# A change to a kernel

A Trainium2 kernel in raw Bass. Each change is traced through the code before it is run; then its result is given, and at the end why.

## The inputs

The reference program's inputs, by name, type and shape:

~~~text
x: float32 [16, 128, 256]
ctx_2048: float32 [16, 128, 256]
mask_BxS2_if1: int32 [16, 128]
L0_attn_W_to_kv: float32 [64, 256]
L0_attn_W_compress: float32 [32, 64]
L0_attn_ln_gamma: float32 [32]
L0_attn_ln_beta: float32 [32]
L0_attn_W_q_comp: float32 [32, 32]
L0_attn_W_kv_comp: float32 [64, 32]
L0_attn_W_comp2lat: float32 [64, 32]
L0_attn_W_out_res: float32 [256, 64]
L0_attn_b_out_res: float32 [256]
L0_xattn_w_q: float32 [256, 256]
L0_xattn_w_k: float32 [64, 256]
L0_xattn_w_v: float32 [64, 256]
L0_xattn_w_o: float32 [256, 256]
L0_xattn_b_o: float32 [256]
L0_ffn_gate_weight: float32 [32, 256]
L0_ffn_gate_up_proj: float32 [32, 192, 256]
L0_ffn_down_proj: float32 [32, 256, 96]
~~~

## The kernel

This version passes the check below. Parts that the changes do not touch are left out, as marked.

~~~python
import itertools
import concourse.bass as bass
from concourse import mybir
from contextlib import ExitStack
NB, P, D = 16, 128, 256
KC = D // P
NE, NI, TOP = 32, 96, 8
SENT = 7
NG, HG, HD = 8, 4, 8
GD = NG * HD
DL, DC = 64, 32
QR = GD // 2
CR = 3 * QR
KR = CR + 1
# ... lines 15 to 18 left out
H = 64
VW = 66
NTOK = NB * P
SLOTS = NTOK // P
NFULL = NTOK * SENT // P
# ... lines 24 to 45 stand in the diff
AT = {
# ... lines 47 to 57 stand in the diff
           "po": 62.9, "g7": 64, "g8": 73.7, "g9": 74.2, "g10": 75.2, "g11": 75.4, "g12": 75.6, "g13": 75.8, "la1": 77.4 + (SEEN - 1) * PERIOD,
           "la2": 83 + (SEEN - 1) * PERIOD, "la3": 86.5 + (SEEN - 1) * PERIOD},
# ... lines 60 to 72 stand in the diff
    f32, f32r, bf16, i32 = mybir.dt.float32, mybir.dt.float32r, mybir.dt.bfloat16, mybir.dt.int32
    ALU, ACT, AX = mybir.AluOpType, mybir.ActivationFunctionType, mybir.AxisListType.X
    with ExitStack() as ctx:
        def sb(name, shape, dt=f32):
            return ctx.enter_context(nc.sbuf_tensor(name, shape, dt))
# ... lines 78 to 89 left out
        ident = con[:, 0:P]
# ... lines 91 to 102 left out
        diag, at0 = cob[:, at0:at0 + NE], at0 + NE
        ecol, eblk, erow, prow = (cob[:, at0 + n:at0 + n + 1] for n in range(4))
# ... lines 105 to 107 left out
        strict16, base16, ones16, ones = sb("strict16", [P, P], bf16), sb("base16", [P, NE], bf16), sb("ones16", [P, P], bf16), sb("ones", [P, P])
# ... lines 109 to 122 left out
        LN = ("ln1", "lnc", "ln2", "ln3")
        st = {n: two("st_" + n, [P, 6]) for n in LN}
# ... lines 125 to 138 left out
        KA_all = sb("KA", [P, 2 * NG * P], f32r)
        KA = [KA_all[:, p * NG * P:(p + 1) * NG * P].rearrange("p (g m) -> p g m", g=NG) for p in range(2)]
        va = two("va", [P, NG * (HD + 1) + 32])
# ... lines 142 to 146 left out
        VC = sb("VC", [P, 2, HG, P])
# ... lines 148 to 152 left out
        tot, rtot, ksum, rk = (one() for _ in range(4))
# ... lines 154 to 158 left out
        cc, jnk = sb("cc", [P, 3]), con[:, P:P + 5 * SLOTS].rearrange("p (n s) -> p n s", n=5)
        ge, oh = con[:, P + 5 * SLOTS:P + 5 * SLOTS + NLATE], sb("oh", [P, NLATE])
        begun, old, whole, low, nmine, excl, incl, v2, vr, taken = (one() for _ in range(10))
        NPICK = 2 * NLATE
        pick, pickp = sb("pick", [P, NPICK]), sb("pickp", [P, NE])
        found = pool_a[:, 8 * PITCH:8 * PITCH + NPICK]
# ... lines 165 to 171 stand in the diff
        def shared(n):
            return [flat[:, at:at + n] for at in (next(room) for _ in range(2))]
        dst_all = sb("dst_all", [P, 2 * NDST], i32)
        kjnk, ksl, dst = con[:, 3 * P - 4 * TOP:3 * P].rearrange("p (n k) -> p n k", n=4), two("ksl", [P, 2]), [dst_all[:, 2 * n:2 * n + 2] for n in range(NDST)]
        wjnk, wsl = con[:, 3 * P:3 * P + 4 * NE].rearrange("p (a e) -> p a e", a=4), two("wsl", [P, 2])
        th, av, hv = ([u.rearrange("p (j n) -> p j n", j=2) for u in shared(2 * NI)] for _ in range(3))
        xTb = [flat[:, at:at + 2 * D].rearrange("p (j d) -> p j d", j=2) for at in (1536, 2048)]
        yb = [flat[:, at:at + 2 * D].rearrange("p (j d) -> p j d", j=2) for at in (2560, 3072, 3584)] + [wq_sb[:, :, :], ctx_all[:, :].rearrange("p (j d) -> p j d", j=2), sb("yb5", [P, 2, D])[:, :, :]]
        hTb = [VC[0:NI, n, 0:2, :] for n in range(2)]
        spent = wgu_sb[:, :, :, :].rearrange("p k e n -> p (k e n)")
        NFIN = 5
        fin = [pool_a[:, 18 * D - SENT * D:]] + [u[:, 0:SENT * D].bitcast(f32) for u in (KA_all, Q2_all)] + [spent[:, n * SENT * D:(n + 1) * SENT * D] for n in range(2)]
        total = [wo_sb[:, 0, :], wo_sb[:, 1, :]] + [VC[:, n, 2:4, :].rearrange("p h n -> p (h n)") for n in range(2)]
        two_rows = NM[:, :, :].rearrange("p h n -> p (h n)")
        def place(b):
# ... lines 187 to 200 stand in the diff
                 "XT xtc gu th av bv hT hts Y yc w k dst fsum fadd").split()
        S = {n: ctx.enter_context(nc.semaphore("s_" + n)) for n in names}
        def several(name, n):
            S[name] = [ctx.enter_context(nc.semaphore(f"s_{name}{k}")) for k in range(n)]
        for name, n in (("x_in", 2), ("xT_in", 2), ("ctx_in", 2), ("sc", 2), ("bl", FEED), ("pr", FEED), ("fin", NFIN), ("out", 4)):
            several(name, n)
        def nth(name, b, k=1):
            return b * PER.get(name, 1) + k
# ... lines 209 to 217 left out
        def schedule(engine, steps):
            for step, b in ORDER[engine]:
                steps[step](b)
        @block.sync
        def _(sp):
# ... lines 223 to 258 left out
            def n3(b):
                if b == 1:
                    sp.wait_ge(S["pad"], 2)
                    sp.dma_start(rows[NE * REG * P:, :], pad[:, :]).then_inc(S["padded"], 16)
            def store(b):
                sp.wait_ge(S["fadd"], nth("fadd", b))
                sp.dma_start(out[b], total[b % 4]).then_inc(S["out"][b % 4], 16)
# ... lines 266 to 272 stand in the diff
            for q in range(NPAIR):
                if 2 * q == NA:
                    sp.wait_ge(S["lists"], 4)
                    sp.wait_ge(S["padded"], 16 * (NE + 1))
# ... lines 277 to 279 left out
                if q == 4:
                    sp.wait_ge(S["qT"], nth("qT", NB - 1, 2))
                if q >= FEED:
                    sp.wait_ge(S["XT"], nth("XT", q - FEED))
                    sp.wait_ge(S["w"], nth("w", q - FEED))
# ... lines 285 to 291 stand in the diff
                    store(FETCH[q - 11])
                    kept.append(FETCH[q - 11])
            for b in range(NB):
# ... lines 295 to 299 left out
        def _(pool):
            gp = nc.gpsimd
# ... lines 302 to 343 left out
            def r4(b):
                pool.wait_ge(S["xeps"], nth("xeps", b))
                inv_std("lnc", "mvc", "rsc", b, xeps[b % 2])
            def r7(b):
# ... lines 348 to 350 left out
            def r13(b):
                inv_std("ln2", "mv2", "rs2", b)
            def kL(b):
# ... lines 354 to 356 left out
                gp.tensor_copy(KL[0:MR, :].rearrange("p (g m) -> p g m", g=NG), KA[b % 2][0:MR, :, 0:H]).then_inc(S["kl"], 1)
            def r17(b):
# ... lines 359 to 362 left out
            def wo_(b):
                inv_std("ln3", "mv3", "rs3", b)
            def xT(b):
# ... lines 366 to 370 left out
                    gp.tensor_copy(pad[:, ROW - 1:ROW], tok8[:, NB:NB + 1]).then_inc(S["pad"], 1)
                gp.tensor_copy(rowb[b % 2][:, ROW - 1:ROW], tok8[:, b:b + 1]).then_inc(S["tokrow"], 1)
            def sc(k):
                def f(b):
                    if k == 0:
                        pool.wait_ge(S["tokrow"], nth("tokrow", b))
# ... lines 377 to 395 stand in the diff
            for dst, src in ((l_comp, wcompT), (l_tokv, wtokv)):
                act.dma_start(dst, src).then_inc(S["w_tok"], 16)
            def copy(o, i):
                return ac.activation(o, i, ACT.Copy)
            act.wait_ge(S["setup_p"], 1)
            copy(wc[:, :, :], V_PS[:, 0:KC * DC].rearrange("p (k c) -> p k c", k=KC)).then_inc(S["folded"], 1)
            def mk(_):
# ... lines 403 to 405 left out
            def r7(b):
                act.wait_ge(S["rsn"], nth("rsn", b))
                copy(v_sb[b % 2][:, 0:DC], R_PS[b % 2][:, 4 * DC:5 * DC]).then_inc(S["v_sb"], 1)
            def r8(b):
# ... lines 410 to 417 left out
            def r10(b):
                act.wait_ge(S["smax"], nth("smax", b))
                ac.activation(prob[b % 2][:, :], R_PS[b % 2][:, 0:P], ACT.Exp, bias=nmax[b % 2][:, :], accum_out=den[b % 2][:, :]).then_inc(S["p"], 1)
            def r11(b):
                act.wait_ge(S["pT"], nth("pT", b))
                copy(probT[b % 2][:, :], R_PS[b % 2][:, 0:P]).then_inc(S["pT_sb"], 1)
            def r12(b):
                act.wait_ge(S["oT"], nth("oT", b))
                copy(oT_sb[b % 2][0:DC + 1, :], R_PS[b % 2][0:DC + 1, 0:P]).then_inc(S["oT_sb"], 1)
            def r15(b):
                act.wait_ge(S["x1nT"], nth("x1nT", b))
                copy(x1nT[b % 2][:, :], R_PS[b % 2][:, 0:D]).then_inc(S["x1nT_sb"], 1)
            def r16(b):
# ... lines 431 to 434 left out
            def q_rows(hf):
                def f(b):
                    act.wait_ge(S["qT"], nth("qT", b, hf + 1))
                    if hf == 0 and b >= 2:
                        act.wait_ge(S["s"], nth("s", b - 2, 6))
                    copy(Q2[b % 2][0:CR, hf, :, :, :], R_PS[b % 2][0:CR, :].rearrange("p (h a n) -> p a h n", h=HG, a=2)).then_inc(S["Q2"], 1)
                return f
# ... lines 442 to 468 left out
            def s_(i):
                def f(b):
                    act.wait_ge(S["s"], nth("s", b, i + 1))
                    if b > 0 and i % 3 == 0:
                        act.wait_ge(S["pv"], nth("pv", b - 1, i // 3 + 1))
                    ac.activation(PT[:, i, :, :].rearrange("p h n -> p (h n)"), ring_bank(f"s{i}", b)[:, :], ACT.Exp,
                                  scale=float(HD) ** -0.5).then_inc(S["e"], 1)
                return f
            def pv(n):
                def f(b):
                    act.wait_ge(S["pv"], nth("pv", b, n + 1))
                    if b > 0:
                        act.wait_ge(S["vt"], nth("vt", b - 1, n + 1))
                    copy(VC[:, n, :, :].rearrange("p h n -> p (h n)"), V_PS[:, :]).then_inc(S["vc"], 1)
                return f
            def oT_(b):
                act.wait_ge(S["oT2"], nth("oT2", b))
                copy(oT2[b % 2][:, :], ring_bank("oT", b)[:, 0:D]).then_inc(S["oT2_sb"], 1)
            def xT(b):
                act.wait_ge(S["xT"], nth("xT", b))
                copy(xTs[b % 2][:, :], ring_bank("xT", b)[:, 0:D]).then_inc(S["xT_sb"], 1)
            def g1(b):
# ... lines 491 to 493 left out
                ac.activation(ev[b % 2][:, 0:NE], ring_bank("lg", b)[:, 0:NE], ACT.Exp, bias=nlmax[b % 2][:, :]).then_inc(S["eall"], 1)
            def xt(q):
                act.wait_ge(S["XT"], nth("XT", q))
# ... lines 497 to 505 stand in the diff
                    act.wait_ge(S["av"], nth("av", q - 2))
                ac.activation(th[q % 2], GU_PS[q % 2][:, 0:4 * NI].rearrange("p (j n) -> p j n", j=2)[:, :, 0:NI], ACT.Tanh, scale=0.5).then_inc(S["th"], 1)
            def hts(q):
# ... lines 509 to 515 stand in the diff
                    stored(act, q - FEED)
                copy(yb[q % FEED], Y_PS[q % 2][:, :].rearrange("p (j d) -> p j d", j=2)).then_inc(S["yc"], 1)
            def fetch(b):
                epoch = sum(last < b for last in EPOCH)
# ... lines 520 to 522 left out
                if 3 <= b < NB - 2:
                    act.wait_ge(S["fsum"], nth("fsum", b - 3, 4))
# ... lines 525 to 543 stand in the diff
        def _(dve):
            v = nc.vector
            def stats(ln, src, sm, b):
                v.bn_stats(st[ln][b % 2][:, :], src)
# ... lines 548 to 555 left out
            def mi(_):
# ... lines 557 to 569 left out
            def mk(_):
                dve.wait_ge(S["w_kv"], 2 * 16)
                v.tensor_scalar(padcol[:, :], mcol[:, :], 0.0, -BIG, ALU.is_equal, ALU.mult).then_inc(S["pc"], 1)
            def r1(b):
                dve.wait_ge(S["x_in"][b % 2], landed(b))
                stats("ln1", xin[b % 2][:, :], "mv1", b)
            def r4(b):
# ... lines 577 to 616 left out
                v.tensor_tensor(kN3[b % 2][:, :, 1, :], ring_bank("kv", b)[:, 0:GD].rearrange("p (f c) -> p f c", f=2),
                                kN3[b % 2][:, :, 0, :].bitcast(f32), ALU.subtract).then_inc(S["klo"], 1)
            def mx(u):
                pair, at = u % 3, KR + HG * (u // 3)
                def f(b):
                    if u == 0 and b == 0:
                        dve.wait_ge(S["setup_g"], 11)
                    dve.wait_ge(S["mx"], nth("mx", b, u + 1))
                    if u == 0 and b > 0:
                        dve.wait_ge(S["cT"], nth("cT", b - 1))
                    scores = ring_bank(f"mx{u}", b)[:, :]
                    if pair < 2:
                        last = v.tensor_reduce(NM[:, 2 + pair, at:at + HG], scores.rearrange("p (g m) -> p g m", g=HG), AX, ALU.max, negate=True)
                    else:
                        last = v.tensor_reduce(NM[:, 0:2, at:at + HG], scores.rearrange("p (a g m) -> p a g m", a=2, g=HG), AX, ALU.max, negate=True)
                    last.then_inc(S["rmax"], 1)
                return f
            def on(n):
                def f(b):
                    heads = ring_bank(f"vt{n}", b)[:, :].rearrange("p (h g d) -> p g h d", h=HG, g=4)
                    rd = rdx[b % 2][:, :].rearrange("p (n g h) -> p n g h", n=2, g=4)[:, n, :, :].unsqueeze(3)
                    dve.wait_ge(S["vt"], nth("vt", b, n + 1))
                    v.reciprocal(rd, heads[:, :, :, HD:HD + 1]).then_inc(S["rdx"], 1)
                    dve.wait_ge(S["rdx"], nth("rdx", b, n + 1))
                    v.tensor_tensor(o_nat[b % 2][:, n * P:(n + 1) * P].rearrange("p (g h d) -> p g h d", g=4, h=HG), heads[:, :, :, 0:HD],
                                    rd.to_broadcast([P, 4, HG, HD]), ALU.mult).then_inc(S["on"], 1)
                return f
            def wo_(b):
                dve.wait_ge(S["wo"], nth("wo", b))
                dve.wait_ge(S["x1b"], nth("x1b", b))
                v.tensor_tensor(x2[:, b, :], ring_bank("wo", b)[:, 0:D], x2[:, b, :], ALU.add).then_inc(S["x2"], 1)
                dve.wait_ge(S["x2"], nth("x2", b))
                stats("ln3", x2[:, b, :], "mv3", b)
            def n3(b):
# ... lines 651 to 654 left out
            def g1(b):
# ... lines 656 to 660 left out
                v.tensor_reduce(nlmax[b % 2][:, :], ring_bank("lg", b)[:, 0:NE], AX, ALU.max, negate=True).then_inc(S["nlmax"], 1)
            def g2(b):
# ... lines 663 to 668 left out
            def g3(b):
# ... lines 670 to 672 left out
            def g4(b):
# ... lines 674 to 677 left out
            def g5(b):
# ... lines 679 to 694 stand in the diff
                    by = 2 ** n
                    dve.wait_ge(S["cu"], nth("cu", b, n + 1))
                    v.tensor_tensor(cum[n + 1][:, TOP:], cum[n][:, TOP:], cum[n][:, TOP - by:2 * TOP - by], ALU.add).then_inc(S["cu"], 1)
                return f
            def g9(b):
# ... lines 700 to 703 left out
            def g10(b):
# ... lines 705 to 707 left out
            def g11(b):
                dve.wait_ge(S["e8k"], nth("e8k", b))
                v.match_replace(mr2[:, :], e8k[:, :], ev[b % 2][:, :], -9.0).then_inc(S["mr2"], 1)
            def g12(b):
                dve.wait_ge(S["mr2"], nth("mr2", b))
                v.scalar_tensor_tensor(ce0[:, :], mr2[:, 0:NE], -7.0, ev[b % 2][:, 0:NE], ALU.is_lt, ALU.mult).then_inc(S["ce0"], 1)
            def g13(b):
                dve.wait_ge(S["ce0"], nth("ce0", b))
                dve.wait_ge(S["rk"], nth("rk", b))
# ... lines 717 to 722 stand in the diff
                dve.wait_ge(S["p8"], nth("p8", b))
                v.tensor_scalar(idx[b % 2][:, :], rowb[b % 2][:, D + NE:D + NE + TOP], -1.0, None, ALU.add).then_inc(S["idx"], 1)
            def blocks_up_to(o, n, col):
                v.scalar_tensor_tensor(jnk[:, n, :], iota_s, cc[:, col:col + 1], ones[:, 0:SLOTS], ALU.is_le, ALU.mult, accum_out=o[:, :]).then_inc(S["grp"], 1)
            def chosen(n):
                v.tensor_scalar(ge[:, 0:n], iota_i[:, 0:n], excl[:, :], None, ALU.is_ge).then_inc(S["cums"], 1)
            def picked(n):
                v.tensor_scalar(pick[:, 0:n], oh[:, 0:n], ecol, None, ALU.mult).then_inc(S["pick"], 1)
                v.scalar_tensor_tensor(pick[:, n:2 * n], iota_i[:, 0:n], v2[:, :], oh[:, 0:n], ALU.add, ALU.mult).then_inc(S["pick"], 1)
# ... lines 732 to 734 left out
                v.tensor_scalar(tbl_i[:, NBLK + a:NBLK + a + n], f[:, n:2 * n], float(DUMMY), None, ALU.add).then_inc(S["lists"], 1)
                v.tensor_scalar(mine[:, a:a + n], f[:, n:2 * n], float(P), prow, ALU.mult, ALU.add).then_inc(S["lists"], 1)
            def la1(_):
                o = ring_bank("la1", 0)
                dve.wait_ge(S["tab"], 1)
                v.tensor_scalar(cc[:, 0:2], o[:, 0:2], float(P - 1), None, ALU.add).then_inc(S["grp"], 1)
                v.tensor_copy(cc[:, 2:3], o[:, 2:3]).then_inc(S["grp"], 1)
# ... lines 742 to 746 left out
                v.tensor_tensor(low[:, :], old[:, :], whole[:, :], ALU.min).then_inc(S["grp"], 1)
                dve.wait_ge(S["grp"], 6)
                v.scalar_tensor_tensor(nmine[:, :], begun[:, :], whole[:, :], low[:, :], ALU.min, ALU.subtract).then_inc(S["grp"], 1)
            def la2(_):
                dve.wait_ge(S["tab"], 2)
                v.tensor_copy(excl[:, :], ring_bank("la2", 0)[:, 0:1]).then_inc(S["cums"], 1)
                dve.wait_ge(S["cums"], 1)
                v.tensor_tensor(incl[:, :], excl[:, :], nmine[:, :], ALU.add).then_inc(S["cums"], 1)
                v.scalar_tensor_tensor(v2[:, :], old[:, :], eblk, excl[:, :], ALU.add, ALU.subtract).then_inc(S["cums"], 1)
                chosen(NA)
                dve.wait_ge(S["cums"], 4)
                v.scalar_tensor_tensor(oh[:, 0:NA], iota_i[:, 0:NA], incl[:, :], ge[:, 0:NA], ALU.is_lt, ALU.mult, accum_out=taken[:, :]).then_inc(S["cums"], 1)
                dve.wait_ge(S["cums"], 5)
                picked(NA)
# ... lines 761 to 790 stand in the diff
                    dve.wait_ge(S["grp"], 13)
                    v.tensor_tensor(incl[:, :], excl[:, :], nmine[:, :], ALU.add).then_inc(S["cums"], 1)
                    v.scalar_tensor_tensor(v2[:, :], low[:, :], eblk, excl[:, :], ALU.add, ALU.subtract).then_inc(S["cums"], 1)
                    chosen(NLATE)
                    dve.wait_ge(S["cums"], 9)
                    v.scalar_tensor_tensor(oh[:, :], iota_i[:, 0:NLATE], incl[:, :], ge[:, :], ALU.is_lt, ALU.mult).then_inc(S["cums"], 1)
                    dve.wait_ge(S["cums"], 10)
                    picked(NLATE)
                elif q == LATE[1]:
# ... lines 800 to 805 stand in the diff
                if q >= 2:
# ... lines 807 to 821 left out
            def ab(q):
                halves = GU_PS[q % 2][:, 0:4 * NI].rearrange("p (j n) -> p j n", j=2)
                dve.wait_ge(S["th"], nth("th", q))
                v.scalar_tensor_tensor(av[q % 2], th[q % 2], 1.0, halves[:, :, 0:NI], ALU.add, ALU.mult).then_inc(S["av"], 1)
                dve.wait_ge(S["av"], nth("av", q))
                dve.wait_ge(S["w"], nth("w", q))
                if q >= 2:
                    dve.wait_ge(S["hT"], nth("hT", q - 2))
                for j in range(2):
                    last = v.scalar_tensor_tensor(hv[q % 2][:, j, :], av[q % 2][:, j, :], wsl[q % 2][:, j:j + 1], halves[:, j, NI:2 * NI], ALU.mult, ALU.mult)
                last.then_inc(S["bv"], 1)
# ... lines 833 to 838 left out
            def other_sums(b):
# ... lines 840 to 843 left out
                v.tensor_tensor(total[b % 4], two_rows[:, 0:D], two_rows[:, D:], ALU.add).then_inc(S["fsum"], 1)
                dve.wait_ge(S["fsum"], nth("fsum", b, 3))
# ... lines 846 to 861 stand in the diff
                    first_sums(FETCH[q - 3])
                if q - 4 in FETCH:
                    other_sums(FETCH[q - 4])
                    summed.append(FETCH[q - 4])
# ... lines 866 to 870 left out
        def _(pe):
# ... lines 872 to 876 left out
            def halves(o, src):
                for k in range(KC):
                    last = t.transpose(o[:, k * P:(k + 1) * P], src[:, k * P:(k + 1) * P], ident)
                return last
            def product(o, xT, w):
                for k in range(KC):
# ... lines 883 to 888 stand in the diff
                    name, k = READ[step]
                    pe.wait_ge(S[name], nth(name, of, k))
                return RING[n % NRING]
            def r4(b):
# ... lines 893 to 901 left out
            def r6(b):
# ... lines 903 to 906 left out
            def r7(b):
# ... lines 908 to 911 left out
            def r8(b):
# ... lines 913 to 917 left out
            def r9(b):
# ... lines 919 to 921 left out
            def r11(b):
# ... lines 923 to 998 left out
            def s_(i):
                hf, kind = i // 3, i % 3
                def f(b):
                    o = ring(f"s{i}", b)
                    if i == 0:
                        pe.wait_ge(S["Q3c"], nth("Q3c", b))
                    if i == 2:
                        pe.wait_ge(S["kl"], nth("kl", b))
                    later = causTr[:, H:] if kind < 2 else causLr[:, :]
                    t.matmul(o[:, :].rearrange("p (a n) -> p a n", n=H), nident[:, :], later.unsqueeze(1).to_broadcast([P, 2 * HG, H]),
                             start=True, stop=False)
                    for u in range(2):
                        if kind < 2:
                            keys, queries = KA[b % 2][0:MR, HG * hf + 2 * kind + u, :], Q2[b % 2][0:MR, hf, 1, :, :]
                        else:
                            keys, queries = KL[0:MR, P * (2 * hf + u):P * (2 * hf + u + 1)], Q2[b % 2][0:MR, hf, 0, :, :]
                        last = t.matmul(o[:, 2 * P * u:2 * P * (u + 1)].rearrange("p (h n) -> p h n", h=HG), keys, queries, start=False, stop=u == 1)
                    last.then_inc(S["s"], 1)
                return f
# ... lines 1018 to 1060 left out
            def rk_(b):
# ... lines 1062 to 1071 left out
            def counts(o):
                t.matmul(o[:, 0:1], stack[:, NE:], ones16[:, 0:1], start=True, stop=True)
                return t.matmul(o[:, 1:2], stack[:, 0:4 * NE], ones16[:, 0:1], start=True, stop=True)
            def la1(_):
# ... lines 1076 to 1079 left out
            def la2(_):
# ... lines 1081 to 1083 left out
            def la3(_):
# ... lines 1085 to 1087 left out
            def T_(q):
                pe.wait_ge(S["bl"][q % FEED], 32 * (q // FEED + 1))
                if q >= 2:
                    pe.wait_ge(S["xtc"], nth("xtc", q - 2))
                for j in range(2):
# ... lines 1093 to 1121 stand in the diff
            def choose(q, j):
                i = 2 * q + j
                if i == NA:
                    pe.wait_ge(S["lists"], 4)
                expert[i] = pe.value_load(tbl_i[0:1, i:i + 1], min_val=0, max_val=NE - 1)
            def gu(q, j):
                i = 2 * q + j
                if j == 0:
                    pe.wait_ge(S["xtc"], nth("xtc", q))
                    if q >= 2:
                        pe.wait_ge(S["bv"], nth("bv", q - 2))
# ... lines 1133 to 1156 stand in the diff
                if q >= 2:
                    pe.wait_ge(S["yc"], nth("yc", q - 2))
                else:
                    vacated(2 + q)
                for j in range(2):
# ... lines 1162 to 1175 stand in the diff
                    T_(q + 2)
                if q + 1 < NPAIR:
                    gu(q + 1, 0)
                    choose(q + 1, 1)
                hT_(q)
# ... lines 1181 to 1186 stand in the diff
    c[:, 0:P] = np.eye(P)
# ... lines 1188 to 1193 left out
    at = 3 * P
# ... lines 1195 to 1255 left out
~~~

## The check

Each version is built for the chip and then run in the instruction-level simulator with its race detector on. The run must end, and the outputs must be finite and agree with the reference within bounds. A version can fail by a data race, a semaphore race, a deadlock, NaN or inf, wrong values, a read of memory that it has not written, or a refusal by the build. The simulator fills memory that was never written with NaN and refuses most reads of bytes that still belong to an earlier tile.

## Change 1, to the kernel above

~~~diff
--- before.py
+++ after.py
@@ -24,22 +24,22 @@
 NBLK = NFULL + NE
 NPAIR = NBLK // 2
 EPOCH = (5, 10, 13, 15)
-SEEN = EPOCH[2] + 1
-NA = 52
+SEEN = 13
+NA = 56
+EARLY = 5
 NLATE = NBLK - NA
 DUMMY = NE * (SLOTS + 1)
 REG = SLOTS + 1
 ROW = D + NE + TOP + 1
 PITCH = 304
 NRING = 5
-PADS_ACT = {q: (q - 1,) for q in range(1, 23)}
-PADS_SP = {q: (20 + q // 2,) for q in range(4, 24, 2)}
+PADS_ACT = {q: (q - 6,) for q in range(6, 21)}
+PADS_SP = {12: (15, 16), **{q: (q + 4,) for q in range(13, 28)}}
 DONE = [(max(NA + NE, SENT * (last + 1) + NE) + 1) // 2 for last in EPOCH]
-FETCH = {**{44 + 2 * b: b for b in range(6)}, **{57 + 2 * b: 6 + b for b in range(5)}, **{67 + 2 * b: 11 + b for b in range(3)}}
-LATE = (2, 4)
+FETCH = {**{46 + 2 * b: b for b in range(6)}, **{57 + 2 * b: 6 + b for b in range(5)}, **{67 + 2 * b: 11 + b for b in range(3)}}
+LATE = (6, 8)
 FEED = 6
 NDST = 8
-PAUSE_FROM = 13
 C1 = 3 * P + 4 * DC + NG
 C2 = P + NE + NE + NFULL + SLOTS + NE + 4 + TOP + NB + 1
 PERIOD = 18.74
@@ -47,11 +47,11 @@
     "PE": {"r4": -3.9, "r6": 0.5, "r7": 3.5, "kv": 5.8, "r8": 6.8, "r9": 7.9, "r11": 9.9, "r12": 11.9, "kT": 12.6, "r13": 15.3,
            "wqs": 16, "r15": 18.5, "r16": 20.4, "r17": 23.7, "r17b": 25.7, "mx0": 27.1, "mx1": 27.7, "mx2": 28.4, "mx3": 29.2, "mx4": 30.1, "mx5": 31,
            "c": 32.9, "s0": 34.5, "s1": 35.6, "s2": 36.1, "s3": 36.6, "s4": 37.1, "s5": 37.6, "pv0": 38.6, "pv1": 41.3,
-           "vt0": 42.9, "vt1": 44.9, "oT": 48, "wo": 50.8, "xT": 56.9, "lg": 59.3, "T0": 60.5 + (NB - 1) * PERIOD, "T1": 61 + (NB - 1) * PERIOD, "rk": 62.9, "la1": 74.5 + (SEEN - 1) * PERIOD,
+           "vt0": 42.9, "vt1": 44.9, "oT": 48, "wo": 50.8, "xT": 56.9, "lg": 59.3, "rk": 62.9, "la1": 74.5 + (SEEN - 1) * PERIOD,
            "la2": 80 + (SEEN - 1) * PERIOD, "la3": 86.2 + (SEEN - 1) * PERIOD},
     "ACT": {"mk": -7, "r7": 5.7, "kv": 6.3, "r8": 7.3, "r10": 8.2, "r11": 9.3, "r12": 12, "kT": 12.5, "r15": 18.9, "r16": 21.4,
            "r17": 24.6, "r17b": 26.4, "c": 33.8, "s0": 34.9, "s1": 36.4, "s2": 37, "s3": 37.6, "s4": 38.1, "s5": 39.4, "pv0": 40, "pv1": 41.8,
-           "oT": 47.9, "xT": 57.8, "g1": 60.1, "xt0": 60.5 + (NB - 1) * PERIOD, "xt1": 61 + (NB - 1) * PERIOD},
+           "oT": 47.9, "xT": 57.8, "g1": 60.1},
     "DVE": {"r1": -17.3, "mi": -9.85, "r4": -3.1, "r5": -1.1, "r6": 1.1, "r7": 4.8, "mk": 6, "kv": 7.6, "r9": 8.6, "r10": 14.1, "r13": 16.1,
            "wqc": 17, "r16": 22.2, "mx0": 27.9, "mx1": 28.6, "mx2": 29.3, "mx3": 30.2, "mx4": 31, "mx5": 31.8,
             "vt0": 43.5, "vt1": 45.4, "wo": 51.8, "n3": 55.7, "g1": 58.7, "g2": 60.6, "g3": 61.3, "g4": 61.5, "g5": 61.8, "g6": 62.1,
@@ -60,13 +60,35 @@
     "POOL": {"r1": -12, "r4": -2.2, "r7": 3.9, "r13": 17.4, "kL": 29.5, "r17": 46.3, "wo": 51.5, "xT": 60, "sc0": 74.6, "sc1": 77.4, "sc2": 80.5,
            "sc3": 82.6, "sc4": 84.5, "sc5": 86.4, "sc6": 87.7},
     "SP": {"ldx": -6.0, "ldc": -2.0, "n3": 42.5, **{f"w{n}": 25.0 + 12.0 * n for n in range(10)}}}
-ONCE = {"mi", "mk", "wqs", "wqc", "la1", "la2", "la3", "T0", "T1", "xt0", "xt1"} | {f"w{n}" for n in range(10)}
-ORDER = {e: [(s, b) for _, s, b in sorted((at + PERIOD * b, s, b) for s, at in steps.items() for b in range(NB) if s not in ONCE or b == 0)] for e, steps in AT.items()}
+ONCE = {"mi", "mk", "wqs", "wqc", "la1", "la2", "la3"} | {f"w{n}" for n in range(10)}
+PAIR0, PAIR = 47.1, 3.2
+SOON = {**{f"g{n}": (-6, -9, -12.5) for n in range(8, 14)}, **{f"sc{k}": (-6, -26.3 + 18.74 + 1.1 * k - (0, 2.8, 5.9, 8, 9.9, 11.8, 13.1)[k], -11 + 1.1 * k - (0, 2.8, 5.9, 8, 9.9, 11.8, 13.1)[k]) for k in range(SENT)}}
+END = {
+    "PE": {"oT": 46.9, "wo": 50.1, "xT": 53.3, "lg": 56.5, "rk": 59.7},
+    "ACT": {"oT": 47.3, "xT": 53.6, "g1": 57},
+    "DVE": {"wo": 50.6, "n3": 52.2, "g1": 56.9, "g2": 57.9, "g3": 58, "g4": 58.1, "g5": 58.2, "po": 60.3, "g6": 61, "g7": 61.1},
+    "POOL": {"r17": 28.5, "wo": 51.3}}
+PAIRS = {
+    "PE": {"T0": 41.5, "T1": 41.6, "G0": 45.2, **{f"P{q}": PAIR0 + PAIR * q for q in range(EARLY)}, "cn": 59.8, "pk": 63},
+    "ACT": {"xt0": 42, "xt1": 42.1, "th0": 46.6, **{f"P{q}": PAIR0 + 0.4 + PAIR * q for q in range(EARLY)}},
+    "DVE": {**{f"me{q}": PAIR0 - 2.7 + PAIR * q for q in range(EARLY + 1)}, "me0": 44.2, **{f"ab{q}": PAIR0 - 0.3 + PAIR * q for q in range(EARLY + 1)}, "ab0": 47,
+            "cn": 60.5, "pl": 63.8},
+    "POOL": {"st0": 56, "st1": 57.5, "st2": 59, "st3": 60.5, "st4": 65.2},
+    "SP": {}}
+def when(engine, step, at, b):
+    if b == NB - 1 and step in END.get(engine, {}):
+        at = END[engine][step]
+    elif b >= SEEN and step in SOON:
+        at += SOON[step][b - SEEN]
+    return at + PERIOD * b
+ORDER = {e: [(s, b) for _, s, b in sorted([(when(e, s, at, b), s, b) for s, at in steps.items() for b in range(NB) if s not in ONCE or b == 0]
+                                          + [(at + PERIOD * (NB - 1), s, 0) for s, at in PAIRS[e].items()])] for e, steps in AT.items()}
+ENDING = [(s, NB - 1) for s in ("oT", "wo", "xT", "lg", "rk")]
 READ = {"kv": ("klo", 1), "kT": ("KA", 1), **{f"mx{u}": ("rmax", u + 1) for u in range(6)}, "c": ("Q3c", 1),
         **{f"s{i}": ("e", i + 1) for i in range(6)}, **{f"vt{n}": ("on", n + 1) for n in range(2)},
         "oT": ("oT2_sb", 1), "wo": ("x2", 1), "xT": ("xT_sb", 1), "lg": ("eall", 1), "rk": ("pt", 1),
         "la1": ("grp", 2), "la2": ("cums", 1), "la3": ("lists", 2)}
-USES = [(s, b) for s, b in ORDER["PE"] if s in READ]
+USES = [(s, b) for s, b in ORDER["PE"] if s in READ and (s, b) not in ENDING]
 TURN = {use: k for k, use in enumerate(USES)}
 def decoder_kernel(nc, x, xT, ctxT, maskT, wgu, wd, gateT, wtokv, wcompT, woutresT, wc2l, wqkv, gb, bout, bo,
                    wq, wkv, wo, con1, con2, out):
@@ -165,7 +187,6 @@
         tbl_i = sb("tbl_i", [P, 2 * NBLK + NE], i32)
         tbl_f, mine = sb("tbl_f", [P, NBLK]), sb("mine", [P, NBLK])
         pad = sb("pad", [P, PITCH])
-        pause = sb("pause", [P, 320])
         xblk = [u.rearrange("p (j d) -> p j d", j=2) for u in [pool_a[:, n * 2 * PITCH:(n + 1) * 2 * PITCH] for n in range(4)]
                 + [u[:, :, :, :].rearrange("p a t c -> p (a t c)")[:, 0:2 * PITCH].bitcast(f32) for u in qN]]
         flat, room = PT[:, :, :, :].rearrange("p s h n -> p (s h n)"), iter(range(0, 4096, 2 * NI))
@@ -187,14 +208,17 @@
             return b % 3 if b < NB - 2 else 3 + b - (NB - 2)
         bank = [ctx.enter_context(nc.psum_tensor(f"bank{n}", [P, 512], f32)) for n in range(8)]
         R_PS, V_PS, RING = bank[0:2], bank[2], bank[3:8]
-        XT_PS, GU_PS, HT_PS, Y_PS = bank[0:2], bank[2:4], [bank[4], bank[7]], bank[5:7]
+        XT_PS, GU_PS, HT_PS, Y_PS = bank[0:2], bank[2:4], [bank[4 if q <= EARLY or q % 2 == 0 else 7] for q in range(NPAIR)], bank[5:7]
+        END_PS = bank[7][:, :]
         def ring_bank(use, b):
+            if (use, b) in ENDING:
+                return END_PS
             return RING[TURN[use, b] % NRING]
         PER = dict(Q2=2, qT=2, mx=6, rmax=6, s=6, e=6, pv=2, vc=2, vt=2, rdx=2, on=2, cu=4, gu=2, keep=2, mr1=2, e8=2, fsum=4)
         names = ("wsum w_tok w_first w_kv w_small w_more wgu wd setup_v setup_g setup_p folded zw "
                  "cen mv1 xeps c mvc rsc chat chatT chT qkv rc rsn qk v_sb qkT qkT_sb "
                  "ss smax p rden pT pT_sb oT oT_sb o1 x1 mv2 rs2 x1b x1nT x1nT_sb q qh ql qT Q2 "
-                 "pause kv klo va vl kl kT KA pc tokrow pad padded "
+                 "kv klo va vl kl kT KA pc tokrow pad padded "
                  "mx rmax cT Q3c s e pv vc vt rdx on oT2 oT2_sb wo x2 ve mv3 rs3 x2n "
                  "xT xT_sb lg nlmax eall e8 mr1 M16 rtot cu keep e8k mr2 ce0 rk ce rnk pt p8 idx ms "
                  "tab snap grp cums pick lists "
@@ -266,7 +290,7 @@
             schedule("SP", {"ldx": ldx, "ldc": ldc, "n3": n3, **{f"w{n}": w(n) for n in range(10)}})
             sp.wait_ge(S["lists"], 1)
             for p in range(2):
-                sp.wait_ge(S["sc"][p], 16 * SENT * SEEN // 2)
+                sp.wait_ge(S["sc"][p], 16 * SENT * ((SEEN + 1 - p) // 2))
             sp.wait_ge(S["x1b"], NB)
             sp.wait_ge(S["x1nT"], NB)
             kept = []
@@ -285,7 +309,7 @@
                     sp.wait_ge(S["dst"], nth("dst", q - FEED))
                 for j in range(2):
                     sp.dma_start(xblk[q % FEED][:, j, 0:ROW], rows[bass.ds(blk[j] * P, P), 0:ROW]).then_inc(S["bl"][q % FEED], 16)
-                if q == 4:
+                if q == min(PADS_SP):
                     sp.wait_ge(S["lists"], 3)
                 pads(sp, PADS_SP.get(q, ()))
                 if q - 11 in FETCH:
@@ -377,19 +401,19 @@
                         pool.wait_ge(S["x2n"], nth("x2n", b))
                         pool.wait_ge(S["ce"], nth("ce", b))
                         pool.wait_ge(S["idx"], nth("idx", b))
-                    elif b >= PAUSE_FROM:
-                        gp.memset(pause[:, :], 0.0).then_inc(S["pause"], 1)
-                        pool.wait_ge(S["pause"], (SENT - 1) * (b - PAUSE_FROM) + k)
                     gp.indirect_dma_start(out=rows, out_offset=bass.IndirectOffsetOnAxis(ap=idx[b % 2][:, k:k + 1], axis=0),
                                           in_=rowb[b % 2][:, :], in_offset=None).then_inc(S["sc"][b % 2], 16)
                 return f
-            schedule("POOL", {"kL": kL, "r1": r1, "r4": r4, "r7": r7, "r13": r13, "r17": r17, "wo": wo_, "xT": xT, **{f"sc{k}": sc(k) for k in range(SENT)}})
-            for q in range(NPAIR):
+            def scatter(q):
                 pool.wait_ge(S["yc"], nth("yc", q))
                 pool.wait_ge(S["dst"], nth("dst", q))
                 for j in range(2):
                     gp.indirect_dma_start(out=parts, out_offset=bass.IndirectOffsetOnAxis(ap=dst[q % NDST][:, j:j + 1], axis=0),
                                           in_=yb[q % FEED][:, j, :], in_offset=None, bounds_check=NTOK * SENT - 1, oob_is_err=False).then_inc(S["pr"][q % FEED], 16)
+            schedule("POOL", {"kL": kL, "r1": r1, "r4": r4, "r7": r7, "r13": r13, "r17": r17, "wo": wo_, "xT": xT, **{f"sc{k}": sc(k) for k in range(SENT)},
+                              **{f"st{q}": lambda _, q=q: scatter(q) for q in range(EARLY)}})
+            for q in range(EARLY, NPAIR):
+                scatter(q)
         @block.scalar
         def _(act):
             ac = nc.scalar
@@ -497,9 +521,6 @@
                 if q >= 2:
                     act.wait_ge(S["gu"], nth("gu", q - 2, 2))
                 copy(xTb[q % 2], XT_PS[q % 2][:, :].rearrange("p (j d) -> p j d", j=2)).then_inc(S["xtc"], 1)
-            schedule("ACT", {"xt0": lambda _: xt(0), "xt1": lambda _: xt(1), "mk": mk, "r7": r7, "r8": r8, "r10": r10, "r11": r11, "r12": r12, "r15": r15, "r16": r16, "r17": q_rows(0), "r17b": q_rows(1),
-                      "kv": kv, "kT": kT, "c": c, **{f"s{i}": s_(i) for i in range(6)}, "pv0": pv(0), "pv1": pv(1),
-                      "oT": oT_, "xT": xT, "g1": g1})
             def tanh(q):
                 act.wait_ge(S["gu"], nth("gu", q, 2))
                 if q >= 2:
@@ -509,7 +530,7 @@
                 act.wait_ge(S["hT"], nth("hT", q))
                 if q >= 2:
                     act.wait_ge(S["Y"], nth("Y", q - 2))
-                copy(hTb[q % 2], HT_PS[q % 2][0:NI, 0:2 * P].rearrange("p (j n) -> p j n", j=2)).then_inc(S["hts"], 1)
+                copy(hTb[q % 2], HT_PS[q][0:NI, 0:2 * P].rearrange("p (j n) -> p j n", j=2)).then_inc(S["hts"], 1)
             def yc(q):
                 act.wait_ge(S["Y"], nth("Y", q))
                 if q >= FEED:
@@ -525,19 +546,24 @@
                 elif b >= NB - 2:
                     act.wait_ge(S["Y"], nth("Y", NPAIR - 1))
                 act.dma_start(fin[place(b)], parts[b * P * SENT:(b + 1) * P * SENT, :].rearrange("(p k) d -> p (k d)", k=SENT)).then_inc(S["fin"][place(b)], 16)
-            tanh(0)
-            for q in range(NPAIR):
+            def pair(q):
                 if q + 2 < NPAIR:
                     xt(q + 2)
                 hts(q)
                 if q + 1 < NPAIR:
                     tanh(q + 1)
-                if q == 1:
+                if q == min(PADS_ACT):
                     act.wait_ge(S["lists"], 3)
                 pads(act, PADS_ACT.get(q, ()))
                 yc(q)
                 if q in FETCH:
                     fetch(FETCH[q])
+            schedule("ACT", {"xt0": lambda _: xt(0), "xt1": lambda _: xt(1), "th0": lambda _: tanh(0), **{f"P{q}": lambda _, q=q: pair(q) for q in range(EARLY)},
+                      "mk": mk, "r7": r7, "r8": r8, "r10": r10, "r11": r11, "r12": r12, "r15": r15, "r16": r16, "r17": q_rows(0), "r17b": q_rows(1),
+                      "kv": kv, "kT": kT, "c": c, **{f"s{i}": s_(i) for i in range(6)}, "pv0": pv(0), "pv1": pv(1),
+                      "oT": oT_, "xT": xT, "g1": g1})
+            for q in range(EARLY, NPAIR):
+                pair(q)
             for b in range(NB - 2, NB):
                 fetch(b)
         @block.vector
@@ -679,16 +705,16 @@
                 dve.wait_ge(S["rtot"], nth("rtot", b))
                 v.tensor_scalar(cum[0][:, TOP:], e8[:, :], rtot[:, :], None, ALU.mult).then_inc(S["cu"], 1)
                 dve.wait_ge(S["M16"], nth("M16", b))
-                if b == SEEN + 1:
+                if b == SEEN:
                     dve.wait_ge(S["tab"], 1)
                 v.tensor_tensor(Msum[b % 2][:, :], Msum[(b + 1) % 2][:, :], M16[b % 2][:, :], ALU.add).then_inc(S["ms"], 1)
-                if b in EPOCH:
-                    g = EPOCH.index(b)
+                if b in EPOCH or b + 1 == SEEN:
                     dve.wait_ge(S["ms"], nth("ms", b))
                     if b + 1 == SEEN:
                         v.tensor_copy(seen4[:, :].rearrange("p (k e) -> p k e", k=4), Msum[b % 2][:, :].unsqueeze(1).to_broadcast([P, 4, NE]))
                         v.tensor_copy(stack[:, 3 * NE:].rearrange("p (k e) -> p k e", k=2), Msum[b % 2][:, :].unsqueeze(1).to_broadcast([P, 2, NE])).then_inc(S["snap"], 1)
                     else:
+                        g = EPOCH.index(b)
                         v.tensor_copy(stack[:, (g + 1) * NE:(g + 2) * NE], Msum[b % 2][:, :]).then_inc(S["snap"], 1)
             def sums(n):
                 def f(b):
@@ -717,6 +743,8 @@
                 v.tensor_scalar(rowb[b % 2][:, D:D + NE], ce0[:, :], rk[:, :], 0.5, ALU.mult, ALU.mult).then_inc(S["ce"], 1)
             def po(b):
                 dve.wait_ge(S["rnk"], nth("rnk", b))
+                if b == NB - 1:
+                    dve.wait_ge(S["tab"], 4)
                 v.tensor_tensor(pt[:, :], ring_bank("rk", b)[:, 0:NE], M16[b % 2][:, :], ALU.mult).then_inc(S["pt"], 1)
                 dve.wait_ge(S["pt"], nth("pt", b))
                 v.max(rowb[b % 2][:, D + NE:D + NE + TOP], pt[:, :]).then_inc(S["p8"], 1)
@@ -761,30 +789,15 @@
             def la3(_):
                 dve.wait_ge(S["tab"], 3)
                 listed(0, NA, ring_bank("la3", 0))
-            schedule("DVE", {"la1": la1, "la2": la2, "la3": la3, "mi": mi, "mk": mk, "r1": r1, "r4": r4, "r5": r5, "r6": r6, "r7": r7, "r9": r9, "r10": r10, "r13": r13, "wqc": wq_centred, "r16": r16,
-                      "kv": kv, **{f"mx{u}": mx(u) for u in range(6)}, "vt0": on(0), "vt1": on(1), "wo": wo_, "n3": n3,
-                      "g1": g1, "g2": g2, "g3": g3, "g4": g4, "g5": g5, **{f"g{6 + n}": sums(n) for n in range(3)}, "g9": g9, "g10": g10, "g11": g11,
-                      "g12": g12, "g13": g13, "po": po})
-            dve.wait_ge(S["tab"], 4)
-            v.tensor_scalar(cc[:, 0:2], GU_PS[1][:, 0:2], float(P - 1), None, ALU.add).then_inc(S["grp"], 1)
-            dve.wait_ge(S["grp"], 8)
-            v.tensor_tensor(vr[:, :], cc[:, 0:1], erow, ALU.add).then_inc(S["grp"], 1)
-            blocks_up_to(begun, 3, 0)
-            blocks_up_to(old, 4, 1)
-            dve.wait_ge(S["grp"], 11)
-            v.tensor_scalar(pickp[:, :], diag, vr[:, :], None, ALU.mult).then_inc(S["pick"], 1)
-            v.scalar_tensor_tensor(nmine[:, :], begun[:, :], old[:, :], taken[:, :], ALU.subtract, ALU.subtract).then_inc(S["grp"], 1)
-            v.tensor_tensor(low[:, :], old[:, :], taken[:, :], ALU.add).then_inc(S["grp"], 1)
-            dve.wait_ge(S["lists"], 2)
             def late_read(q):
                 if q == LATE[0]:
                     dve.wait_ge(S["tab"], 6)
                     dve.wait_ge(S["hts"], nth("hts", q))
-                    v.tensor_copy(excl[:, :], HT_PS[q % 2][:, 2 * P:2 * P + 1]).then_inc(S["cums"], 1)
+                    v.tensor_copy(excl[:, :], HT_PS[q][:, 2 * P:2 * P + 1]).then_inc(S["cums"], 1)
                 elif q == LATE[1]:
                     dve.wait_ge(S["tab"], 7)
                     dve.wait_ge(S["hts"], nth("hts", q))
-                    v.tensor_copy(found[:, :], HT_PS[q % 2][:, 2 * P:2 * P + NPICK]).then_inc(S["cums"], 1)
+                    v.tensor_copy(found[:, :], HT_PS[q][:, 2 * P:2 * P + NPICK]).then_inc(S["cums"], 1)
             def late_list(q):
                 if q == LATE[0]:
                     dve.wait_ge(S["cums"], 6)
@@ -800,6 +813,8 @@
                     dve.wait_ge(S["cums"], 11)
                     listed(NA, NLATE, found)
             def meta(q):
+                if q == 0:
+                    dve.wait_ge(S["lists"], 2)
                 dve.wait_ge(S["bl"][q % FEED], 32 * (q // FEED + 1))
                 if 2 * q == NA:
                     dve.wait_ge(S["lists"], 5)
@@ -846,16 +861,31 @@
                 v.tensor_tensor(total[b % 4], total[b % 4], f[:, 6 * D:], ALU.add).then_inc(S["fsum"], 1)
                 dve.wait_ge(S["fsum"], nth("fsum", b, 4))
                 v.tensor_tensor(total[b % 4], total[b % 4], x2[:, b, :], ALU.add).then_inc(S["fadd"], 1)
+            def cn(_):
+                dve.wait_ge(S["tab"], 4)
+                v.tensor_scalar(cc[:, 0:2], END_PS[:, 64:66], float(P - 1), None, ALU.add).then_inc(S["grp"], 1)
+                dve.wait_ge(S["grp"], 8)
+                v.tensor_tensor(vr[:, :], cc[:, 0:1], erow, ALU.add).then_inc(S["grp"], 1)
+                blocks_up_to(begun, 3, 0)
+                blocks_up_to(old, 4, 1)
+                dve.wait_ge(S["grp"], 11)
+                v.tensor_scalar(pickp[:, :], diag, vr[:, :], None, ALU.mult).then_inc(S["pick"], 1)
+                v.scalar_tensor_tensor(nmine[:, :], begun[:, :], old[:, :], taken[:, :], ALU.subtract, ALU.subtract).then_inc(S["grp"], 1)
+                v.tensor_tensor(low[:, :], old[:, :], taken[:, :], ALU.add).then_inc(S["grp"], 1)
+            def pl(_):
+                dve.wait_ge(S["tab"], 5)
+                v.tensor_copy(tbl_i[:, 2 * NBLK:], END_PS[:, 96:96 + NE]).then_inc(S["lists"], 1)
+            schedule("DVE", {"la1": la1, "la2": la2, "la3": la3, "mi": mi, "mk": mk, "r1": r1, "r4": r4, "r5": r5, "r6": r6, "r7": r7, "r9": r9, "r10": r10, "r13": r13, "wqc": wq_centred, "r16": r16,
+                      "kv": kv, **{f"mx{u}": mx(u) for u in range(6)}, "vt0": on(0), "vt1": on(1), "wo": wo_, "n3": n3,
+                      "g1": g1, "g2": g2, "g3": g3, "g4": g4, "g5": g5, **{f"g{6 + n}": sums(n) for n in range(3)}, "g9": g9, "g10": g10, "g11": g11,
+                      "g12": g12, "g13": g13, "po": po, "cn": cn, "pl": pl,
+                             **{f"me{q}": lambda _, q=q: meta(q) for q in range(EARLY + 1)}, **{f"ab{q}": lambda _, q=q: ab(q) for q in range(EARLY + 1)}})
             summed = []
-            meta(0)
-            dve.wait_ge(S["tab"], 5)
-            v.tensor_copy(tbl_i[:, 2 * NBLK:], HT_PS[1][:, 0:NE]).then_inc(S["lists"], 1)
-            ab(0)
-            for q in range(NPAIR):
-                if q + 1 < NPAIR:
+            for q in range(EARLY, NPAIR):
+                if EARLY < q + 1 < NPAIR:
                     meta(q + 1)
                 late_read(q)
-                if q + 1 < NPAIR:
+                if EARLY < q + 1 < NPAIR:
                     ab(q + 1)
                 late_list(q)
                 if q - 3 in FETCH:
@@ -883,6 +913,10 @@
                     last = t.matmul(o, xT[:, k * P:(k + 1) * P], w[:, k, :], start=k == 0, stop=k == KC - 1)
                 return last
             def ring(use, b):
+                if (use, b) in ENDING:
+                    if use == "oT":
+                        vacated(4)
+                    return END_PS
                 n = TURN[use, b]
                 if n >= NRING:
                     step, of = USES[n - NRING]
@@ -1093,29 +1127,23 @@
                     for k in range(KC):
                         last = t.transpose(XT_PS[q % 2][:, j * D + k * P:j * D + (k + 1) * P], xblk[q % FEED][:, j, k * P:(k + 1) * P], ident)
                 last.then_inc(S["XT"], 1)
-            schedule("PE", {"T0": lambda _: T_(0), "T1": lambda _: T_(1), "la1": la1, "la2": la2, "la3": la3, "r4": r4, "r6": r6, "r7": r7, "r8": r8, "r9": r9, "r11": r11, "r12": r12, "r13": r13, "r15": r15, "r16": r16, "wqs": wq_sums,
+            PE_STEPS = {"la1": la1, "la2": la2, "la3": la3, "r4": r4, "r6": r6, "r7": r7, "r8": r8, "r9": r9, "r11": r11, "r12": r12, "r13": r13, "r15": r15, "r16": r16, "wqs": wq_sums,
                       "r17": q_half(0), "r17b": q_half(1), "kv": kv, "kT": kT, **{f"mx{u}": mx(u) for u in range(6)}, "c": c,
                       **{f"s{i}": s_(i) for i in range(6)}, "pv0": pv(0), "pv1": pv(1), "vt0": vt(0), "vt1": vt(1), "oT": oT_, "wo": wo_,
-                      "xT": xT, "lg": lg, "rk": rk_})
+                      "xT": xT, "lg": lg, "rk": rk_}
             def vacated(n):
                 last = max(k for k in range(len(USES)) if k % NRING == n)
                 step, of = USES[last]
                 name, k = READ[step]
                 pe.wait_ge(S[name], nth(name, of, k))
             def late(q):
-                o = HT_PS[q % 2]
+                o = HT_PS[q]
                 if q == LATE[0]:
                     pe.wait_ge(S["grp"], 13)
                     t.matmul(o[:, 2 * P:2 * P + 1], strict, nmine[:, :], start=True, stop=True).then_inc(S["tab"], 1)
                 elif q == LATE[1]:
                     pe.wait_ge(S["pick"], 5)
                     t.matmul(o[:, 2 * P:2 * P + NPICK], ones[:, :], pick[:, :], start=True, stop=True).then_inc(S["tab"], 1)
-            vacated(0)
-            pe.wait_ge(S["snap"], 4)
-            counts(GU_PS[1]).then_inc(S["tab"], 1)
-            pe.wait_ge(S["lists"], 1)
-            pe.wait_ge(S["wgu"], 8 * 16)
-            pe.wait_ge(S["wd"], 2 * 16)
             expert = {}
             def one_of(e):
                 return slice(e, e + 1) if isinstance(e, int) else bass.ds(e, 1)
@@ -1133,24 +1161,26 @@
                     elif q == 0:
                         pe.wait_ge(S["vc"], nth("vc", NB - 1, 2))
                     else:
-                        pe.wait_ge(S["grp"], 8)
+                        vacated(0)
                 for k in range(KC):
                     last = t.matmul(GU_PS[q % 2][:, j * 2 * NI:(j + 1) * 2 * NI], xTb[q % 2][:, j, k * P:(k + 1) * P],
                                     wgu_sb[:, k, one_of(expert[i]), :].squeeze(1), start=k == 0, stop=k == KC - 1)
                 last.then_inc(S["gu"], 1)
             def hT_(q):
                 pe.wait_ge(S["bv"], nth("bv", q))
-                if q >= 2:
+                if q == 0:
+                    vacated(1)
+                elif q <= EARLY + 1:
+                    pe.wait_ge(S["hts"], nth("hts", q - 1))
+                elif q == EARLY + 2:
+                    pe.wait_ge(S["lists"], 3)
+                else:
                     pe.wait_ge(S["hts"], nth("hts", q - 2))
-                elif q == 0:
-                    vacated(1)
-                else:
-                    pe.wait_ge(S["lists"], 3)
                 if q == LATE[-1] + 2:
                     pe.wait_ge(S["cums"], 11)
                 late(q)
                 for j in range(2):
-                    last = t.transpose(HT_PS[q % 2][0:NI, j * P:(j + 1) * P], hv[q % 2][:, j, :], ident)
+                    last = t.transpose(HT_PS[q][0:NI, j * P:(j + 1) * P], hv[q % 2][:, j, :], ident)
                 last.then_inc(S["hT"], 1)
             def dn(q):
                 pe.wait_ge(S["hts"], nth("hts", q))
@@ -1162,14 +1192,21 @@
                     last = t.matmul(Y_PS[q % 2][:, j * D:(j + 1) * D], hTb[q % 2][:, j, :], wd_sb[:, one_of(expert[2 * q + j]), :].squeeze(1),
                                     start=True, stop=True)
                 last.then_inc(S["Y"], 1)
-            choose(0, 0)
-            choose(0, 1)
-            gu(0, 0)
-            gu(0, 1)
-            vacated(4)
-            pe.wait_ge(S["pick"], 3)
-            t.matmul(HT_PS[1][:, 0:NE], ones[:, :], pickp[:, :], start=True, stop=True).then_inc(S["tab"], 1)
-            for q in range(NPAIR):
+            def first(_):
+                pe.wait_ge(S["lists"], 1)
+                pe.wait_ge(S["wgu"], 8 * 16)
+                pe.wait_ge(S["wd"], 2 * 16)
+                choose(0, 0)
+                choose(0, 1)
+                gu(0, 0)
+                gu(0, 1)
+            def cn(_):
+                pe.wait_ge(S["snap"], 5)
+                counts(END_PS[:, 64:66]).then_inc(S["tab"], 1)
+            def pk(_):
+                pe.wait_ge(S["pick"], 3)
+                t.matmul(END_PS[:, 96:96 + NE], ones[:, :], pickp[:, :], start=True, stop=True).then_inc(S["tab"], 1)
+            def pair(q):
                 if q + 1 < NPAIR:
                     choose(q + 1, 0)
                 if q + 2 < NPAIR:
@@ -1181,6 +1218,9 @@
                 if q + 1 < NPAIR:
                     gu(q + 1, 1)
                 dn(q)
+            schedule("PE", {**PE_STEPS, "T0": lambda _: T_(0), "T1": lambda _: T_(1), "G0": first, "cn": cn, "pk": pk, **{f"P{q}": lambda _, q=q: pair(q) for q in range(EARLY)}})
+            for q in range(EARLY, NPAIR):
+                pair(q)
 def shape_constants(np):
     p = np.arange(P)
     c = np.zeros((P, C1), np.float32)
~~~

### Trace

1. The diff, in order.
   - Constants: `SEEN` 14 to 13, `NA` 52 to 56, new `EARLY` = 5, both `PADS_*` maps, `FETCH` (first family from 46 instead of 44), `LATE` to (6, 8), `PAUSE_FROM` gone.
   - `AT`/`ONCE`/`ORDER`: new tables `SOON`, `END`, `PAIRS` and function `when`; `ENDING` leaves `USES`.
   - Buffers: `pause` goes; `HT_PS` becomes a list per q (bank 4 or 7); `END_PS` = bank 7.
   - SP: the `sc` wait and the pad start. Pool: `scatter`, with five early calls. ACT: `pair`, five early.
   - DVE: `g5` snapshots (`snap`, `tab`), `po` wait, `cn`, `pl`, early `meta`/`ab`, and a loop from 5.
   - PE: `ring`, `late`, `gu`, `hT_`, `first`, `cn`, `pk`, `pair`.

2. Sizes. `NFULL` = 16\*7 = 112, `NBLK` = 144, `NPAIR` = 72, `NLATE` = 88, `NPICK` = 176. `late` writes columns 256..432 of a 512-column bank. `ge` spans con 208..296, below `kjnk` at 352. Does the first list fill? 13 blocks give 91 blocks' worth of rows; 32 experts lose at most 127 rows each, so at least 60 whole blocks exist, above 56. Closed.

3. Snapshots. `g5` now increments `snap` at b = 5, 10, 12, 13, 15, five times, and PE `cn` waits for 5. The third is b = 12, the `SEEN` snapshot. At b = 13 DVE overwrites `stack[:, 3*NE:4*NE]`, which la1's matmul reads; `if b == SEEN: dve.wait_ge(S["tab"], 1)` orders it. PE la1 sits at 299.4 and g5(13) at 305.4, so no cycle. For partition group 3 the first list takes zero blocks, so `taken` stays consistent.

4. `sc` wait: p = 0 gives 16\*7\*7 (b = 0..12 even), p = 1 gives 16\*7\*6 (b = 1..11). The counts match the scatters of b < 13. The `rowb` reuse wait that keeps b = 13 from mixing with b = 11 lies in lines left out.

5. Pads. ACT q = 6..20 writes pads 0..14; SP q = 12 writes 15, 16 and q = 13..27 writes 17..31. That is 32, all issued before SP's wait for `16 * (NE + 1)` at q = 28. Closed.

6. Bank 7 at the end. oT(15) waits `vacated(4)`; every entry of `USES` is earlier in PE order (la3 is at 30.0 + 15 periods, oT at 46.9). wo needs oT2_sb, xT needs x2n made from x2, lg needs xT_sb, and rk follows from eall. Can `counts` collide with `po` reading the same bank? `po` at b = 15 waits `tab` 4, which `counts` raises. `pk` waits `pick` 3, raised after po's `pt` wait and after the `grp` 8 wait. Closed.

7. Bank 4 for q = 0..6: `hT_` waits `vacated(1)`, then hts(q-1). q = 7 uses bank 7 and waits `lists` 3, raised by `pl`. q = 8 waits hts(6), and its `late` waits `pick` 5, after the excl copy. q = 10 waits `cums` 11, after the found copy. Closed.

8. Early pairs over live memory. xTb lies in PT, read by pv1 (PE 41.3). T0 is at 41.5; the Trainium skill's TensorE page says matmuls complete in program order, so XT(0) implies that pv1 is done. hTb lies in VC, read by vt1 at 44.9; hT(0) comes at 47.1. GU bank 2 waits vc(15, 2), and bank 3 waits `vacated(0)`. Pool's st0..st3 come before its xT(15), yet yc(3) needs only steps placed before 57.5. No cycle is found.

9. `FETCH` keys now: 46, 48, 50, 52, 54, 56 (b 0..5); 57, 59, 61, 63, 65 (b 6..10); 67, 69, 71. `DONE` = 44, 55, 65, 72, so each key lies past its epoch's figure. The keys 56 and 57 are adjacent; before, the neighbours were 54 and 57.

10. Does any loop rely on spacing? The DVE loop calls `first_sums(FETCH[q - 3])`, then `other_sums(FETCH[q - 4])`.
    - q = 49: first_sums(0). q = 50: other_sums(0). Good.
    - q = 59: q-3 = 56, so first_sums(5).
    - q = 60: q-3 = 57 gives first_sums(6), and q-4 = 56 gives other_sums(5) after it.
    - q = 61: other_sums(6).
    
    So block 6's first sum is issued between the two parts of block 5. In the old map the call for 54 was finished at q = 58, before q = 60.

11. Effect. `PER["fsum"]` is 4, so block 5 owns counts 21..24 and block 6 starts at 25. The printed part of `other_sums` shows one increment for `total = two_rows[:, 0:D] + two_rows[:, D:]`, then a wait for the third count, then a further add. After first_sums(5) the count is 21; first_sums(6) should raise it to 22 on its one increment. Block 5's waits are then each met one increment early: the wait for 23 can pass before the write of `total[1]` raises 24, and the next add reads `total[1]`.
    
    `two_rows` is one buffer with no parity, so block 6's partial sum would also replace block 5's before it is used. Lines 833 to 838 and 840 to 843 are left out, so that write is inferred from the four counts per block.

12. Does DVE queue order save this? The Trainium skill's VectorE page says that the automatic per-op DRAIN does not make a same-engine read-after-write safe; here a semaphore or an explicit drain is needed. The early-met waits no longer give one. If first_sums held a wait on block 5's later counts, this would be a hang; no printed line shows such a wait, and the queue order with the count 3 wait makes one needless in the old code.

13. Forecast. The riskiest new sharing, bank 7 among PE, ACT and DVE, closes by its waits. The defect is the swapped sums at q = 60, certain on every schedule. It is likely met first as unordered DVE accesses to `two_rows` and `total[1]`; wrong values for block 5 would follow, and a hang is the lesser alternative.

Verdict before the run: it fails with a data race (chance of passing: 8 in 100).

### Result

The version deadlocked.

~~~text
DeadlockException: Deadlock detected!
simulate(): machine quiescent with 6 timeline(s) still parked — deadlock:
  Core 0: DVE waits for an instruction of its own.
  Core 0: DVE is stuck at I-9327 (TensorTensor, kernel.py:853): s_fsum (Sem219) is 23 and must be >= 25. DVE I-9327 (TensorTensor, kernel.py:853) would add 1, but DVE is stuck at it; 40 more instructions would add to it.
  Core 0: SP is stuck at I-2776 (DMACopy, kernel.py:289): s_fadd (Sem220) is 5 and must be >= 6. DVE I-9334 (TensorTensor, kernel.py:863) would add 1, but comes 4 instructions after I-9327, where DVE is stuck; 10 more instructions would add to it.
  Core 0: PL is stuck at I-4284 (EventSemaphore, just before kernel.py:411): s_yc (Sem215) is 62 and must be >= 63. ACT I-6383 (Activation, kernel.py:423) would add 1, but comes 8 instructions after I-6371, where ACT is stuck; 9 more instructions would add to it.
  Core 0: PE is stuck at I-16783 (EventSemaphore, just before kernel.py:1183): s_bv (Sem211) is 62 and must be >= 63. DVE I-9350 (TensorScalarPtr, kernel.py:846) would add 1, but comes 15 instructions after I-9327, where DVE is stuck; 9 more instructions would add to it.
  Core 0: ACT is stuck at I-6371 (DMACopy, kernel.py:548): s_fsum (Sem219) is 23 and must be >= 24. DVE I-9327 (TensorTensor, kernel.py:853) would add 1, but DVE is stuck at it; 40 more instructions would add to it.
~~~

## Trying a fix

Step 10 found it. DVE stands in first_sums(6) at line 853: `s_fsum` 23 is block 5's two counts plus block 6's first; 25 is `nth("fsum", 6, 1)`. Both sums meet only at q = 60, so issuing `other_sums` first restores block order there alone.

~~~diff
--- before.py
+++ after.py
@@ -889,9 +889,9 @@
                     ab(q + 1)
                 late_list(q)
-                if q - 3 in FETCH:
-                    first_sums(FETCH[q - 3])
                 if q - 4 in FETCH:
                     other_sums(FETCH[q - 4])
                     summed.append(FETCH[q - 4])
+                if q - 3 in FETCH:
+                    first_sums(FETCH[q - 3])
             for b in range(NB):
                 if b not in summed:
~~~

At q = 60 block 5 raises 23 and 24 before block 6 raises 25 and 26, so each wait meets its own count, and `two_rows` is read before block 6 replaces it. ACT's wait for 24 and SP's for `fadd` 6 are then met by earlier DVE work. No total changes. The risk is a wrong value in the many new sharings that the hang hid, chiefly on bank 7 or in the late lists. Chance of passing: 82 in 100.

The patched version passed the check.

The run confirms that with `other_sums` issued first no wait is stuck and the outputs agree; the version was not run on a chip. The patch cures the fault and keeps the new `FETCH`; at q = 60 `first_sums(6)` only gives up its place ahead of `other_sums(5)`. No other keys are adjacent. That `first_sums` raises two counts, and that it writes `two_rows`, rests on left-out lines.

## Why change 1 failed

The rule comes from the code and the message: an in-order engine cannot pass a wait whose missing increments stand later in its own queue. Before the change, keys 54 and 57 left a whole trip between `other_sums(5)` and `first_sums(6)`. The Trainium skill's page on debugging hangs lists unsatisfiable semaphore waits as a cause, and the VectorE queue is strict FIFO, so a chip would hang too (not run).

The trace in hindsight. Step 10 found the right place, q = 60, and the right order. Step 11 then went wrong. It gave `first_sums` "its one increment" and looked only at block 5's waits, which it called "met one increment early".

The waits of block 6 were never counted. `nth` gives absolute targets, so a wait of block 6 for the count that it has just raised cannot be met while counts of block 5 are still queued behind it.

`PER` has `fsum=4`, and `other_sums` prints one increment, a wait for `nth("fsum", b, 3)` and one more increment. That left two increments to lines not printed, so `first_sums` could well hold both, as a dependent pair.

Step 12 cited the rule that a same-engine read-after-write on DVE needs a semaphore or an explicit drain. That rule made a wait inside `first_sums` likely, yet the step asked only about a wait on block 5's later counts, and step 13 ranked the hang second. Step 13's race on `two_rows` and `total[1]` was not reached: DVE stops before `other_sums(5)`. The patched version finishes block 5's sums before block 6's begin.

Step 8 also has a slip that plays no part in the failure: `st3` stands at 60.5 and Pool's `xT` at 60, so only `st0` to `st2` come before xT(15).

To carry over. When a schedule map changes the spacing between items whose work is split over two loop trips, list the calls at each join of the map. Then compare the absolute semaphore target of every wait, the later item's own included, with the increments that can come before it: those issued ahead of it on that engine, and any that other engines can make without waiting for it.
